# Expert phase run over the exact tile count with a short last turn, and the per-tile scale tables and hot masks moved within the Vector schedule

A Trainium2 kernel in raw Bass, reviewed for correctness before it was run.

## The reference

~~~python
import numpy as np
import jax
import jax.numpy as jnp
def _softmax(x, axis=-1):
    return jax.nn.softmax(x, axis=axis)
def _gelu(x):
    return jax.nn.gelu(x, approximate=True)
def _silu(x):
    return jax.nn.silu(x)
def _sigmoid(x):
    return jax.nn.sigmoid(x)
def _layernorm(x, axis=-1, eps=1e-05):
    m = jnp.mean(x, axis=axis, keepdims=True)
    v = jnp.var(x, axis=axis, keepdims=True)
    return (x - m) / jnp.sqrt(v + eps)
def _scatter_add(tgt, idx, src, axis=0):
    return tgt.at[idx].add(src)
def _segment_sum(src, seg, n):
    return jax.ops.segment_sum(src, seg, n)
kernel_name = 'mk_cond_resid_d1_seqx_r2_44c137'
def setup_inputs(seed: int=0):
    np.random.seed(seed)
    _w = jnp.asarray
    def _rec_inputs():
        import jax
        import jax.numpy as jnp
        _rk = jax.random.key(seed)
        x = 7.22e-05 + 1 * jax.random.normal(jax.random.fold_in(_rk, 1), (8, 512, 512), jnp.float32)
        _lenS = 512 - jax.random.randint(jax.random.fold_in(_rk, 7), (8,), 0, max(1, 512 // 4) + 1, jnp.int32)
        _lenS2 = 512 - jax.random.randint(jax.random.fold_in(_rk, 8), (8,), 0, max(1, 512 // 4) + 1, jnp.int32)
        cond_64 = -0.104238 + 1.01173 * jax.random.normal(jax.random.fold_in(_rk, 11), (8, 64), jnp.float32)
        return (x, cond_64)
    x, cond_64 = _rec_inputs()
    def _L0_cond_setup():
        import jax, jax.numpy as jnp
        import numpy as np
        B, S, H = (4, 1024, 512)
        E = 8
        M = 256
        K = 2
        N_SHARED = 2
        SM = M * N_SHARED
        G = 64
        GE_TEMP = 1.0
        ALPHA = 0.001
        SEQ_AUX = True
        NORM_TOPK = True
        COS_TEMP = 0.78
        CONS_ALPHA = 0.01
        LEAKY_SLOPE = 0.01
        EPS_COS = 1e-08
        def _leaky(x):
            return jnp.where(x >= 0, x, LEAKY_SLOPE * x)
        def _moe_forward(hidden_states, g, wt, wg, w_gate, w_up, w_down, sw_gate, sw_up, sw_down):
            b, s, h = hidden_states.shape
            x = hidden_states.reshape(-1, h)
            T = x.shape[0]
            logits_h = x @ wt.T
            logits_g = g @ wg.T
            logits_g = jnp.repeat(logits_g, s, axis=0)
            logits = (logits_h + logits_g / GE_TEMP) / (1.0 + 1.0 / GE_TEMP)
            scores = jax.nn.softmax(logits, axis=-1)
            topk_w, topk_idx = jax.lax.top_k(scores, K)
            if K > 1 and NORM_TOPK:
                topk_w = topk_w / (topk_w.sum(-1, keepdims=True) + 1e-20)
            onehot = jax.nn.one_hot(topk_idx.reshape(b, s * K), E, dtype=jnp.float32)
            ce = onehot.sum(1) / (s * K / E)
            aux_loss = (ce * scores.reshape(b, s, E).mean(1)).sum(1).mean() * ALPHA
            gp = _leaky(jnp.einsum('th,ehm->etm', x, w_gate))
            up = jnp.einsum('th,ehm->etm', x, w_up)
            y_all = jnp.einsum('etm,emh->eth', gp * up, w_down)
            y_sel = y_all[topk_idx, jnp.arange(T)[:, None], :]
            y = (y_sel * topk_w[..., None]).sum(1).reshape(b, s, h)
            p = _leaky(hidden_states @ sw_gate) * (hidden_states @ sw_up) @ sw_down
            y = y + p
            num = jnp.sum(y * p, -1)
            den = jnp.maximum(jnp.linalg.norm(y, axis=-1), EPS_COS) * jnp.maximum(jnp.linalg.norm(p, axis=-1), EPS_COS)
            closs = CONS_ALPHA * jnp.mean(num / den / (1.0 + COS_TEMP))
            return (y, aux_loss + closs)
        key = jax.random.key(seed)
        ks = jax.random.split(key, 12)
        sh = 1.0 / np.sqrt(H)
        sm = 1.0 / np.sqrt(M)
        ssm = 1.0 / np.sqrt(SM)
        sg = 1.0 / np.sqrt(G)
        return {'hidden_states': jax.random.normal(ks[0], (B, S, H), jnp.float32), 'g': jax.random.normal(ks[1], (B, G), jnp.float32), 'wt': jax.random.uniform(ks[2], (E, H), jnp.float32, -sh, sh), 'wg': jax.random.uniform(ks[3], (E, G), jnp.float32, -sg, sg), 'w_gate': jax.random.uniform(ks[4], (E, H, M), jnp.float32, -sh, sh), 'w_up': jax.random.uniform(ks[5], (E, H, M), jnp.float32, -sh, sh), 'w_down': jax.random.uniform(ks[6], (E, M, H), jnp.float32, -sm, sm), 'sw_gate': jax.random.uniform(ks[7], (H, SM), jnp.float32, -sh, sh), 'sw_up': jax.random.uniform(ks[8], (H, SM), jnp.float32, -sh, sh), 'sw_down': jax.random.uniform(ks[9], (SM, H), jnp.float32, -ssm, ssm)}
    _L0_cond_all = _L0_cond_setup()
    _L0_cond_in = {k: v for k, v in _L0_cond_all.items() if k in ('wt', 'wg', 'w_gate', 'w_up', 'w_down', 'sw_gate', 'sw_up', 'sw_down')}
    del _L0_cond_all
    return {'x': x, 'cond_64': cond_64, 'L0_cond_wt': _L0_cond_in['wt'], 'L0_cond_wg': _L0_cond_in['wg'], 'L0_cond_w_gate': _L0_cond_in['w_gate'], 'L0_cond_w_up': _L0_cond_in['w_up'], 'L0_cond_w_down': _L0_cond_in['w_down'], 'L0_cond_sw_gate': _L0_cond_in['sw_gate'], 'L0_cond_sw_up': _L0_cond_in['sw_up'], 'L0_cond_sw_down': _L0_cond_in['sw_down']}
def reference(x, cond_64, L0_cond_wt, L0_cond_wg, L0_cond_w_gate, L0_cond_w_up, L0_cond_w_down, L0_cond_sw_gate, L0_cond_sw_up, L0_cond_sw_down):
    import jax
    import jax.numpy as jnp
    def _L0_cond_ref(hidden_states, g, wt, wg, w_gate, w_up, w_down, sw_gate, sw_up, sw_down):
        import jax, jax.numpy as jnp
        import numpy as np
        B, S, H = (4, 1024, 512)
        E = 8
        M = 256
        K = 2
        N_SHARED = 2
        SM = M * N_SHARED
        G = 64
        GE_TEMP = 1.0
        ALPHA = 0.001
        SEQ_AUX = True
        NORM_TOPK = True
        COS_TEMP = 0.78
        CONS_ALPHA = 0.01
        LEAKY_SLOPE = 0.01
        EPS_COS = 1e-08
        def _leaky(x):
            return jnp.where(x >= 0, x, LEAKY_SLOPE * x)
        def _moe_forward(hidden_states, g, wt, wg, w_gate, w_up, w_down, sw_gate, sw_up, sw_down):
            b, s, h = hidden_states.shape
            x = hidden_states.reshape(-1, h)
            T = x.shape[0]
            logits_h = x @ wt.T
            logits_g = g @ wg.T
            logits_g = jnp.repeat(logits_g, s, axis=0)
            logits = (logits_h + logits_g / GE_TEMP) / (1.0 + 1.0 / GE_TEMP)
            scores = jax.nn.softmax(logits, axis=-1)
            topk_w, topk_idx = jax.lax.top_k(scores, K)
            if K > 1 and NORM_TOPK:
                topk_w = topk_w / (topk_w.sum(-1, keepdims=True) + 1e-20)
            onehot = jax.nn.one_hot(topk_idx.reshape(b, s * K), E, dtype=jnp.float32)
            ce = onehot.sum(1) / (s * K / E)
            aux_loss = (ce * scores.reshape(b, s, E).mean(1)).sum(1).mean() * ALPHA
            gp = _leaky(jnp.einsum('th,ehm->etm', x, w_gate))
            up = jnp.einsum('th,ehm->etm', x, w_up)
            y_all = jnp.einsum('etm,emh->eth', gp * up, w_down)
            y_sel = y_all[topk_idx, jnp.arange(T)[:, None], :]
            y = (y_sel * topk_w[..., None]).sum(1).reshape(b, s, h)
            p = _leaky(hidden_states @ sw_gate) * (hidden_states @ sw_up) @ sw_down
            y = y + p
            num = jnp.sum(y * p, -1)
            den = jnp.maximum(jnp.linalg.norm(y, axis=-1), EPS_COS) * jnp.maximum(jnp.linalg.norm(p, axis=-1), EPS_COS)
            closs = CONS_ALPHA * jnp.mean(num / den / (1.0 + COS_TEMP))
            return (y, aux_loss + closs)
        y, _ = _moe_forward(hidden_states, g, wt, wg, w_gate, w_up, w_down, sw_gate, sw_up, sw_down)
        return y
    x = x + _L0_cond_ref(x, cond_64, L0_cond_wt, L0_cond_wg, L0_cond_w_gate, L0_cond_w_up, L0_cond_w_down, L0_cond_sw_gate, L0_cond_sw_up, L0_cond_sw_down)
    return x
_drawn_inputs = setup_inputs
def setup_inputs(seed=0):
    import zlib
    import numpy as np
    out = dict(_drawn_inputs(seed))
    spreads = {}
    factors = {}
    for name, (base, spread) in spreads.items():
        noise = np.random.default_rng([zlib.crc32(name.encode()), seed]).standard_normal(out[name].shape)
        drawn = base * np.exp(spread * noise) if base else spread * noise
        out[name] = jnp.asarray(drawn.astype(out[name].dtype))
    for name, factor in factors.items():
        out[name] = (out[name] * factor).astype(out[name].dtype)
    return out
~~~

## The kernel before

This version passed the check below.

Parts that the change does not touch are left out, as marked.

~~~python
import concourse.bass as bass
from concourse import mybir
from contextlib import ExitStack
P = 128
T, H, NE, M, SM, G = 4096, 512, 8, 256, 512, 64
KH = H // P
KM = M // P
KS = SM // P
TOPK = 2
GT = 512
NG = T // GT
TPG = GT // P
NC = T // P
EARLY = 3
U = 4
TILES = -(-(T * TOPK // P + NE - 1) // U) * U
SLOPE = 0.01
SG, SU, SD, FIRST_E = 0, 1, 2, 3
CHUNKS = FIRST_E + 2 * NE
GU_PART = KH * 2 * M
DN_PART = KM * H
E_SIZE = 2 * (GU_PART + DN_PART)
STEP_CHUNKS = [[], [2], [3], [4], [5], [], [6], [7, 8], [11], [12, 13], [14, 15], [16]]
DOWN_CHUNKS = [[], [9, 10], [17, 18]]
LOADS = [[5, 6, 7, 8], [9, 10, 11, 12, 13], [14, 15, 16, 17, 18]]
ROOM_OF = {5: 2, 6: 3, 7: 4, 8: 5, 9: 6, 10: 7, 11: 8, 12: 9, 13: 10, 15: 11, 16: 13, 17: 12, 18: 15}
HOTS_STEP = 4
POOL_LEAKY = 2 * KS
C_ID, C_TRI, C_IOTA, C_REV, C_SCAN, C_TOK, C_W = 0, 128, 256, 384, 392, 648, 680
def moe_kernel(nc, x, xT, wtT, wgT, condT, w_gate, w_up, w_down, sw_gate, sw_up, sw_down, consts, out):
    F32, F32R, F16, BF16, I32 = (mybir.dt.float32, mybir.dt.float32r, mybir.dt.float16, mybir.dt.bfloat16,
                                 mybir.dt.int32)
    ALU, ACT, AX = mybir.AluOpType, mybir.ActivationFunctionType, mybir.AxisListType
# ... lines 34 to 36 left out
    with ctx:
        def sb(name, shape, dt=F32):
            return ctx.enter_context(nc.sbuf_tensor(name, shape, dt))
        def under(name, shape, dt):
            with nc.sbuf_tensor(name, shape, dt) as t:
                return t
        def sem(name):
            return ctx.enter_context(nc.semaphore(name))
        def sems(name, n):
            return [sem(f"{name}{i}") for i in range(n)]
        WIDE = EARLY
        X_TURN = 1
        assert U == KH
        YW = 2 * TPG
        YB = 4
        slot_rows = nc.dram_tensor("slot_rows", (TILES * P, H), F32, kind="Internal").ap()
# ... lines 53 to 92 left out
        X = CHUNKS
# ... lines 94 to 157 left out
        bank = [ctx.enter_context(nc.psum_tensor(f"bank{i}", [P, 512], F32)) for i in range(8)]
# ... lines 159 to 217 left out
        def _(sp):
            def load_chunk(n):
# ... lines 220 to 228 left out
                for dst, src in chunk_loads(n):
                    sp.dma_start(dst, src).then_inc(ch_in[n % 4], 16)
            sp.dma_start(wt_sb[:, :, :], wtT_v).then_inc(wt_in, 16)
            for j, g in enumerate(order):
# ... lines 233 to 246 left out
            load_chunk(SD)
            load_chunk(FIRST_E)
            load_chunk(FIRST_E + 1)
            sp.wait_ge(lo_ok, 2)
            sp.wait_ge(hi_ok, 2)
            for g in range(EARLY):
                if g < EARLY - 1:
                    sp.dma_start(acc[:, g * TPG:(g + 1) * TPG, :],
                                 x[g * GT:(g + 1) * GT, :].rearrange("(c p) h -> p c h", p=P)).then_inc(x_in, 16)
                sp.wait_ge(xhi_ok, g * KH + KH)
                sp.wait_ge(xlo_ok, g * KH + KH)
                if g < EARLY - 1:
                    sp.dma_start(xa, xT_v[:, :, (g + 1) * GT:(g + 2) * GT]).then_inc(xa_in, 16)
                else:
                    sp.dma_start(xa, x[g * GT:(g + 1) * GT, :].rearrange("(c p) h -> p c h", p=P)).then_inc(x_in, 16)
                for n in LOADS[g]:
                    load_chunk(n)
            sp.wait_ge(p_mm, EARLY * TPG)
            sp.dma_start(xa_late, xT_v[:, :, EARLY * GT:(EARLY + 1) * GT]).then_inc(xa_in, 16)
            with sp.Fori(0, TILES // U) as j:
                for b in range(U):
                    sp.wait_ge(ey_ok, j * U + (b + 1))
                    sp.dma_start(slot_rows[bass.ds((j * U + b) * P, P), :], ysb[:, b, :]).then_inc(y_out[b], 16)
            def late(g, first=False, last=False, first_old=None, q0=None):
                for t in range(TPG):
                    if not first:
                        sp.wait_ge(z_out[t], g * 16 - 16 * EARLY)
                    sp.dma_start(z[:, t, :], x[bass.ds((g * TPG + t) * P, P), :]).then_inc(z_in[t], 16)
                if not last:
                    sp.wait_ge(xhi_ok, g * KH + KH)
                    sp.wait_ge(xlo_ok, g * KH + KH)
                    sp.dma_start(xa_late, xT_v[:, :, bass.ds(g * GT + GT, GT)]).then_inc(xa_in, 16)
                if first_old is not None:
                    for o in range(TPG):
                        sp.wait_ge(comb_ok, q0 + 2 * (o + 1))
                        sp.dma_start(out[bass.ds((first_old + o) * P, P), :], acc[:, bass.ds(first_old + o, 1), :]
# ... lines 283 to 286 left out
            sp.wait_ge(ex_tr, TILES)
            late(EARLY, first=True, first_old=0, q0=0)
            with sp.Fori(EARLY + 1, EARLY + WIDE) as g:
                late(g, first_old=g * TPG - TPG * EARLY, q0=g * YW - YW * EARLY)
# ... lines 291 to 296 left out
        def _(pool):
            def times_token(k):
                pool.wait_ge(hots_ok, k + 1)
                nc.gpsimd.tensor_tensor(hot_v[k], hot_v[k], cst[:, C_TOK:C_TOK + NC].unsqueeze(2)
                                        .to_broadcast([P, NC, TILES]), ALU.mult).then_inc(tokens_ok, 1)
            def all_sum(n):
                pool.wait_ge(sq_ok, n + 1)
                nc.gpsimd.partition_all_reduce(sq_all[:, n:n + 1], squares[:, n:n + 1], P, bass.bass_isa.ReduceOp.add).then_inc(all_ok, 1)
            for n in (SG, SU):
                all_sum(n)
            pool.wait_ge(xsum_ok, 1)
            nc.gpsimd.partition_all_reduce(sq_all[:, X:X + 1], squares[:, X:X + 1], P, bass.bass_isa.ReduceOp.add).then_inc(xall_ok, 1)
            def sums(n):
                for q in squared(n):
                    pool.wait_ge(sq_ok, q)
                    nc.gpsimd.partition_all_reduce(sq_all[:, q:q + 1], squares[:, q:q + 1], P,
                                                   bass.bass_isa.ReduceOp.add).then_inc(all_ok, 1)
            for g in range(EARLY):
                for m in range(KS):
                    s = g * KS + m
                    if s < POOL_LEAKY:
                        pool.wait_ge(slope_ok, s + 1)
                        nc.gpsimd.tensor_tensor(gs[:, m % 2, :], gs[:, m % 2, :], sloped[:, m, :], ALU.subtract).then_inc(lg_ok, 1)
                    if HOTS_STEP <= s < HOTS_STEP + TOPK:
                        times_token(s - HOTS_STEP)
                    pool.wait_ge(hhi_ok, s + 1)
                    nc.gpsimd.tensor_tensor(ht_early[:, 1, m, :], gs[:, m % 2, :], ht_early[:, 0, m, :], ALU.subtract
                                            ).then_inc(hlo_ok, 1)
# ... lines 325 to 328 left out
            def index_x(i, b):
                nc.gpsimd.tensor_copy(idx_e[:, b:b + 1], slot_tok[:, bass.ds(i, 1)]).then_inc(eidx_ok, 1)
            def gather_x(b):
                nc.gpsimd.indirect_dma_start(out=xg[:, b, :], out_offset=None, in_=x,
                                             in_offset=bass.IndirectOffsetOnAxis(ap=idx_e[:, b:b + 1], axis=0)
                                             ).then_inc(xg_in[b], 16)
            def turn_x(j, b):
                i = j * U + b
                pool.wait_ge(ex_tr, i - (U - 2))
                pool.wait_ge(eidx_ok, i + 1)
                index_x(i + 1, (b + 1) % U)
                gather_x(b)
            pool.wait_ge(map_ok, 1)
            index_x(0, 0)
            pool.wait_ge(hi_ok, ROOM_OF[18] + 1)
            pool.wait_ge(lo_ok, ROOM_OF[18] + 1)
            for b in range(U - 1):
                if b == 2:
                    pool.wait_ge(hi_ok, CHUNKS)
                    pool.wait_ge(lo_ok, CHUNKS)
                pool.wait_ge(eidx_ok, b + 1)
                index_x(b + 1, b + 1)
                gather_x(b)
            turn_x(0, U - 1)
            with pool.Fori(1, TILES // U - 1) as j:
                for b in range(U):
                    turn_x(j, b)
            for b in range(U - 1):
                turn_x(TILES // U - 1, b)
            pool.wait_ge(ex_tr, TILES - U)
            pool.wait_ge(eidx_ok, TILES)
            gather_x(U - 1)
            def index_y(c, b):
                nc.gpsimd.tensor_copy(idx_c[:, b, :], pos[:, :, bass.ds(c, 1)].rearrange("p k o -> p (k o)")).then_inc(cidx_ok, 1)
            def gather_y(n, b):
                for k in range(TOPK):
                    nc.gpsimd.indirect_dma_start(out=yg[:, b, k, :], out_offset=None, in_=slot_rows,
                                                 in_offset=bass.IndirectOffsetOnAxis(ap=idx_c[:, n:n + 1, k:k + 1]
                                                                                     .rearrange("p n k -> p (n k)"), axis=0)
                                                 ).then_inc(yg_in[b], 16)
            def turn_y(q, n, c_next):
                if not isinstance(q, int) or q >= YB:
                    pool.wait_ge(comb_ok, q - (YB - 1))
                pool.wait_ge(cidx_ok, q + 1)
                index_y(c_next, (n + 1) % YW)
                gather_y(n, n % YB)
            def wide_order(g, old):
                return [c for t in range(TPG) for c in (g * TPG + t, old + t)] + [g * TPG + TPG]
            index_y(EARLY * TPG, 0)
            for b in range(U):
                pool.wait_ge(y_out[b], 16 * (TILES // U))
            tiles = wide_order(EARLY, 0)
            for n in range(YW):
                turn_y(n, n, tiles[n + 1])
            with pool.Fori(EARLY + 1, EARLY + WIDE) as g:
                tiles = wide_order(g, g * TPG - TPG * EARLY)
                for n in range(YW):
                    turn_y(g * YW + (n - YW * EARLY), n, tiles[n + 1])
            q0 = YW * WIDE
            for q in range(q0, NC - 1):
                turn_y(q, q % YW, (EARLY + WIDE) * TPG + q - q0 + 1)
            pool.wait_ge(comb_ok, NC - YB)
            pool.wait_ge(cidx_ok, NC)
            gather_y((NC - 1) % YW, (NC - 1) % YB)
        @block.scalar
        def _(act):
            A, C = nc.scalar.activation, ACT.Copy
# ... lines 396 to 431 left out
            def x_high(g):
# ... lines 433 to 439 left out
                for k in range(KH):
                    A(dst[:, 0, k, :], src[:, k, :], C, scale=scale[:, X:X + 1]).then_inc(xhi_ok, 1)
            def shared_gate(s, b, first=False):
                act.wait_ge(gu_mm, s + 1)
                if not first:
                    act.wait_ge(hlo_ok, s - 1)
                pool_leaky = isinstance(s, int) and s < POOL_LEAKY
                A(gs[:, b, :], ps_g[b][:, :], ACT.Relu if pool_leaky else C, scale=inv_sh[:, 0:1]).then_inc(gs_ok, 1)
                if pool_leaky:
                    A(sloped[:, s % KS, :], ps_g[b][:, :], ACT.Relu, scale=inv_sh[:, 2:3]).then_inc(slope_ok, 1)
# ... lines 450 to 469 left out
            def x_high_e(i, b):
                act.wait_ge(ex_tr, i + 1)
                A(xts[:, b, 0, :], ps_x[b][:, :], C, scale=scale[:, X:X + 1]).then_inc(exhi_ok, 1)
            def gate_out(i, b, first=False):
                act.wait_ge(eg_mm, i + 1)
                if not first:
                    act.wait_ge(hsq_ok, i - 1)
                A(ge[:, b, :], ps_gu[b][:, 0:M], C, scale=inv_gu[:, bass.ds(i, 1)]).then_inc(eg_ok, 1)
            def h_square(i, b, b4):
                act.wait_ge(eh_ok, i + 1)
                A(ge[:, b, :], he[:, b, :], ACT.Square, accum_out=h_sq[:, b4:b4 + 1]).then_inc(hsq_ok, 1)
            def h_high_e(i, b):
                act.wait_ge(eh_tr, i + 1)
                A(hts[:, b, 0, :], ps_h[b][:, 0:M], C).then_inc(ehhi_ok, 1)
            def y_rows(i, b, b4, stored):
                act.wait_ge(ey_mm, i + 1)
                if stored is not None:
                    act.wait_ge(y_out[b4], stored)
                A(ysb[:, b4, :], ps_y[b][:, :], C, scale=y_scale[:, b4:b4 + 1]).then_inc(ey_ok, 1)
            def turn(j, last=False):
                static = isinstance(j, int)
                for b in range(U):
                    i = j * U + b
                    gate_out(i, b % 2, first=static and i < 2)
                    if not (last and b >= U - 2):
                        x_high_e(i + 2, b % 2)
                    if not (static and i < 1):
                        h_high_e(i - 1, (b - 1) % 2)
                    h_square(i, b % 2, b)
                    if b >= 2:
                        y_rows(i - 2, b % 2, b - 2, None if static and j == 0 else j * 16)
                    elif not (static and j == 0):
                        y_rows(i - 2, b % 2, b + 2, None if static and j == 1 else j * 16 - 16)
                    if static and j == X_TURN:
                        if b == 0:
                            act.wait_ge(xa_in, EARLY * 16)
                        A(xhl_late[:, 0, b, :], xa_late[:, b, :], C, scale=scale[:, X:X + 1]).then_inc(xhi_ok, 1)
            x_high_e(0, 0)
            x_high_e(1, 1)
            act.wait_ge(tiles_ok, 1)
            turn(0)
            turn(1)
            with act.Fori(2, TILES // U - 1) as j:
                turn(j)
            turn(TILES // U - 1, last=True)
            h_high_e(TILES - 1, 1)
            for i in (TILES - 2, TILES - 1):
                y_rows(i, i % 2, i % U, 16 * (TILES // U - 1))
            act.wait_ge(hsq_ok, TILES)
            act.wait_ge(eh_ok, TILES)
            for m in range(KS):
                shared_gate(EARLY * KS + m, m % 2)
                h_high(EARLY * KS + m, m, ht_late)
            with act.Fori(EARLY + 1, NG) as g:
                x_high(g)
                for m in range(KS):
                    shared_gate(g * KS + m, m % 2)
                    h_high(g * KS + m, m, ht_late)
        @block.vector
        def _(dve):
# ... lines 530 to 536 left out
            V = nc.vector
# ... lines 538 to 542 left out
            def chunk_scale(n):
                dve.wait_ge(all_ok, n + 1 - (n > SD))
                c = slice(n, n + 1)
                power(sq_all[:, c], half_exp[:, c], scale[:, c], inv[:, c]).then_inc(scale_ok, 1)
            def chunk_low(n):
                v, hi, lo = chunk_parts(n)
# ... lines 549 to 553 left out
            def x_scale():
                dve.wait_ge(xsq_act, NG // 2)
                dve.wait_ge(xsq_dve, NG // 2)
                V.tensor_reduce(squares[:, X:X + 1], x_squares[:, :], AX.X, ALU.add).then_inc(xsum_ok, 1)
                dve.wait_ge(xall_ok, 1)
                then(power(sq_all[:, X:X + 1], half_exp[:, X:X + 1], scale[:, X:X + 1], inv[:, X:X + 1]))
                then(V.tensor_scalar(inv_sh[:, 0:2], inv[:, SG:SU + 1], inv[:, X:X + 1], None, ALU.mult))
                V.tensor_scalar(inv_sh[:, 2:3], inv_sh[:, 0:1], -SLOPE, None, ALU.mult).then_inc(xscale_ok, 1)
            for j, g in enumerate(order):
                if j % 2 == 0:
# ... lines 564 to 580 left out
                V.tensor_scalar(lt[:, j % 2, :], ps_lt[j % 2][0:NE, :], bias_sb[:, g:g + 1], 0.5,
                                ALU.add, ALU.mult).then_inc(lt_ok, 1)
                if j == 1:
                    chunk_scale(SG)
# ... lines 585 to 610 left out
            then(V.tensor_tensor(hot1, rev, bc(r1), ALU.is_equal))
            def second_choice():
                then(V.scalar_tensor_tensor(keep, hot1, -2.0, prob, ALU.mult, ALU.add))
                then(V.tensor_reduce(m2, keep, AX.X, ALU.max))
# ... lines 615 to 617 left out
                then(V.tensor_tensor(hot2, rev, bc(r2), ALU.is_equal))
                V.tensor_tensor(member[:, :, :], hot1, hot2, ALU.add).then_inc(member_ok, 1)
            end = etmp[:, 2]
            def weights():
                then(V.tensor_tensor(wsum, m1, m2, ALU.add))
                then(V.tensor_scalar(wsum, wsum, 1e-20, None, ALU.add))
# ... lines 624 to 648 left out
            def slots():
                for k, hot in enumerate((hot1, hot2)):
                    then(V.tensor_tensor(tmp, hot, rank, ALU.mult))
                    then(V.tensor_reduce(small[:, 8 + k], tmp, AX.X, ALU.add))
                then(V.tensor_copy(pos[:, :, :], small[:, 8:10, :]))
                V.tensor_scalar(row_i[:, 0:TOPK, :], pos[:, :, :], P - 1, None, ALU.bitwise_and)
                then(V.tensor_scalar(row_i[:, TOPK:2 * TOPK, :], pos[:, :, :], 7, None, ALU.logical_shift_right))
                then(V.tensor_copy(row_f[:, :, :], row_i[:, :, :]))
                tb = [P, TILES, NE]
                then(V.tensor_tensor(tile_cmp[:, :, :], end.unsqueeze(1).to_broadcast(tb),
                                     cst[:, C_IOTA:C_IOTA + TILES].unsqueeze(2).to_broadcast(tb), ALU.is_le))
                then(V.tensor_reduce(tile_f[:, :], tile_cmp[:, :, :], AX.X, ALU.add))
                then(V.tensor_scalar(tile_f[:, :], tile_f[:, :], float(NE - 1), None, ALU.min))
                V.tensor_copy(tile_exp[:, :], tile_f[0:1, :]).then_inc(route_ok, 1)
            def tile_hots():
                tb = [P, TILES, NE]
                then(V.tensor_tensor(tile_cmp[:, :, :], cst[:, C_IOTA:C_IOTA + NE].unsqueeze(1).to_broadcast(tb),
                                     tile_f[:, :].unsqueeze(2).to_broadcast(tb), ALU.is_equal))
            def tile_scales():
                tb = [P, TILES, NE]
                prod = gs_t[:, 0:TILES * NE].rearrange("p (t e) -> p t e", e=NE)
                dve.wait_ge(hlo_ok, EARLY * KS)
                igu = inv[:, FIRST_E:CHUNKS:2]
                idn = inv[:, FIRST_E + 1:CHUNKS:2]
                for src, dst in ((igu, inv_gu), (idn, inv_dn)):
                    then(V.tensor_tensor(prod, tile_cmp[:, :, :], src.unsqueeze(1).to_broadcast(tb), ALU.mult))
                    then(V.tensor_reduce(dst[:, :], prod, AX.X, ALU.add))
                V.tensor_scalar(inv_gu[:, :], inv_gu[:, :], inv[:, X:X + 1], None, ALU.mult).then_inc(tiles_ok, 1)
                dve.wait_ge(tiles_ok, 1)
            def hot_tiles(k):
                V.tensor_tensor(hot_v[k], cst[:, C_IOTA:C_IOTA + TILES].unsqueeze(1).to_broadcast([P, NC, TILES]),
                                row_f[:, TOPK + k].unsqueeze(2).to_broadcast([P, NC, TILES]), ALU.is_equal
                                ).then_inc(hots_ok, 1)
            def hot_rows(k):
                V.tensor_tensor(hot_row[:, k], cst[:, C_IOTA:C_IOTA + P].unsqueeze(1).to_broadcast([P, NC, P]),
                                row_f[:, k].unsqueeze(2).to_broadcast([P, NC, P]), ALU.is_equal).then_inc(rows_ok, 1)
            def shared_h(s, m, ht, chunks=()):
                b = m % 2
                g = gs[:, b, :]
                if not (isinstance(s, int) and s < POOL_LEAKY):
                    dve.wait_ge(gs_ok, s + 1)
                    V.scalar_tensor_tensor(g, g, SLOPE, g, ALU.mult, ALU.max).then_inc(lg_ok, 1)
# ... lines 691 to 696 left out
                    V.tensor_tensor(ht[:, 1, m, :], g, ht[:, 0, m, :], ALU.subtract).then_inc(hlo_ok, 1)
            def add_p(rows, g, t):
                dve.wait_ge(p_mm, g * TPG + (t + 1))
                V.tensor_tensor(rows, ps_p[t][:, :], rows, ALU.add).then_inc(p_ok, 1)
            def scales(chunks):
                for n in chunks:
                    if n != SD:
                        chunk_scale(n)
            def adds(g):
                dve.wait_ge(x_in, 16 * (g + 1))
                for t in range(TPG):
                    add_p(acc[:, g * TPG + t, :], g, t)
            behind = {0: [second_choice], 1: [weights], 5: [lambda: adds(0), lambda: hot_rows(0)], 6: [lambda: hot_rows(1)],
                      2 * KS: [lambda: adds(1), tile_hots]}
            for g in range(EARLY):
                for m in range(KS):
                    s = g * KS + m
                    if s == 2 * KS:
                        dve.wait_ge(map_mm, 1)
                        V.tensor_scalar(slot_tok[:, :], ps_map[:, 0:TILES], float(T // 2), None, ALU.add).then_inc(map_ok, 1)
                    if s == 2:
                        counts()
                    scales(STEP_CHUNKS[s])
                    shared_h(s, m, ht_early, STEP_CHUNKS[s])
                    for part in behind.get(s, ()):
                        part()
                if g + 1 < EARLY:
                    x_low(g + 1)
                if g == 0:
                    positions()
                    tiles_of_experts()
                    slots()
                    hot_tiles(0)
                    hot_tiles(1)
                chunks = DOWN_CHUNKS[g]
                scales(chunks[:1])
                for i, n in enumerate(chunks):
                    scales(chunks[i + 1:i + 2])
                    if n == CHUNKS - 1:
                        tile_scales()
                    chunk_low(n)
            def expert_h(i, b, b4, first, last=False):
                g, h = ge[:, b, :], he[:, b, :]
                dve.wait_ge(eg_ok, i + 1)
                V.scalar_tensor_tensor(g, g, SLOPE, g, ALU.mult, ALU.max).then_inc(elg_ok, 1)
                dve.wait_ge(elg_ok, i + 1)
                if not first:
                    dve.wait_ge(eh_tr, i - 1)
                V.scalar_tensor_tensor(h, ps_gu[b][:, M:2 * M], inv_gu[:, bass.ds(i, 1)], g, ALU.mult, ALU.mult
                                       ).then_inc(eh_ok, 1)
                if not last:
                    x_low_e(i + 2, b)
                c = slice(b4, b4 + 1)
                dve.wait_ge(hsq_ok, i + 1)
                V.tensor_scalar(h_exp[:, c], h_sq[:, c].bitcast(I32), 24, None, ALU.logical_shift_right).then_inc(hexp_ok, 1)
                dve.wait_ge(hexp_ok, i + 1)
                V.tensor_scalar(h_scale[:, c].bitcast(I32), h_exp[:, c], -TWO23, 204 * TWO23, ALU.mult, ALU.add
                                ).then_inc(hscale_ok, 1)
                V.tensor_scalar(h_inv[:, c].bitcast(I32), h_exp[:, c], TWO23, 50 * TWO23, ALU.mult, ALU.add
                                ).then_inc(hinv_ok, 1)
                dve.wait_ge(hscale_ok, i + 1)
                V.tensor_scalar(h, h, h_scale[:, c], None, ALU.mult).then_inc(hs_ok, 1)
                dve.wait_ge(hinv_ok, i + 1)
                V.tensor_tensor(y_scale[:, c], h_inv[:, c], inv_dn[:, bass.ds(i, 1)], ALU.mult).then_inc(yscale_ok, 1)
            def x_low_e(i, b):
                dve.wait_ge(exhi_ok, i + 1)
                V.scalar_tensor_tensor(xts[:, b, 1, :], ps_x[b][:, :], scale[:, X:X + 1], xts[:, b, 0, :],
                                       ALU.mult, ALU.subtract).then_inc(exlo_ok, 1)
            def h_low_e(i, b):
                dve.wait_ge(ehhi_ok, i + 1)
                V.tensor_tensor(hts[:, b, 1, :], ps_h[b][:, 0:M], hts[:, b, 0, :], ALU.subtract).then_inc(ehlo_ok, 1)
            x_low_e(0, 0)
            x_low_e(1, 1)
            adds(EARLY - 1)
            for i in range(U * (X_TURN + 1)):
                b = i % U
                if i >= U:
                    dve.wait_ge(ey_ok, i - 3)
                expert_h(i, b % 2, b, i < 2)
                if i >= 1:
                    h_low_e(i - 1, (b - 1) % 2)
                if i >= U * X_TURN:
                    dve.wait_ge(xhi_ok, EARLY * KH + b + 1)
                    V.scalar_tensor_tensor(xhl_late[:, 1, b, :], xa_late[:, b, :], scale[:, X:X + 1], xhl_late[:, 0, b, :],
                                           ALU.mult, ALU.subtract).then_inc(xlo_ok, 1)
            with dve.Fori(X_TURN + 1, TILES // U - 1) as j:
                for b in range(U):
                    dve.wait_ge(ey_ok, j * U + (b - 3))
                    expert_h(j * U + b, b % 2, b, False)
                    h_low_e(j * U + (b - 1), (b - 1) % 2)
            for b in range(U):
                i = TILES - U + b
                dve.wait_ge(ey_ok, i - 3)
                expert_h(i, b % 2, b, False, last=b >= U - 2)
                h_low_e(i - 1, (b - 1) % 2)
            h_low_e(TILES - 1, 1)
            def combine(rows, c, q, b, turns):
                dve.wait_ge(yg_in[b], turns * 32)
                V.scalar_tensor_tensor(rows, yg[:, b, 0, :], wts[:, 0, bass.ds(c, 1)], rows, ALU.mult, ALU.add
                                       ).then_inc(half_ok, 1)
                dve.wait_ge(half_ok, q + 1)
                return V.scalar_tensor_tensor(rows, yg[:, b, 1, :], wts[:, 1, bass.ds(c, 1)], rows, ALU.mult, ALU.add
                                              ).then_inc(comb_ok, 1)
            def late(g, q0, first_old=None):
                per = 2 if first_old is not None else 1
                n = 0
                for m in range(KS):
                    shared_h(g * KS + m, m, ht_late)
                    if m == KS - 1 and not (isinstance(g, int) and g == NG - 1):
                        x_low(g + 1)
                    for _ in range((0, per, per, 2 * per)[m]):
# ... lines 808 to 826 left out
        def _(pe):
            mm = nc.tensor.matmul
            ident = cst[:, C_ID:C_ID + P]
            PASSES = ((0, 0), (0, 1), (1, 0))
            pe.wait_ge(wt_in, 16)
            def logits_tr(j):
                pe.wait_ge(lt_ok, j + 1)
                for t in range(TPG):
                    c = order[j] * TPG + t
                    last = nc.tensor.transpose(ps_log[:, c * NE:(c + 1) * NE], lt[:, j % 2, t * P:(t + 1) * P],
                                               ident[0:NE, 0:NE])
                last.then_inc(log_tr, 1)
            for j, g in enumerate(order):
                if j:
# ... lines 841 to 843 left out
                for k in range(KH):
                    if j == 0:
                        pe.wait_ge(x1_in[k], 16)
                    last = mm(ps_lt[j % 2][0:NE, :], wt_sb[:, k, :], x_router(g)[:, k * GT:(k + 1) * GT],
                              start=k == 0, stop=k == KH - 1)
                last.then_inc(lt_mm, 1)
                if j == 0:
                    pe.wait_ge(cst_in, 48)
                    mm(ps_bias[0:NE, 0:NG], wg_sb[:, :], cond_sb[:, :], start=True, stop=True).then_inc(bias_mm, 1)
                if j >= 1:
                    logits_tr(j - 1)
            logits_tr(NG - 1)
            def gate_up(s, m, g, first=False):
                b = m % 2
                xhl = xhl_early if early(g) else xhl_late
                if not first:
                    pe.wait_ge(h_ok, s - 1)
                for which, ps in ((0, ps_g), (1, ps_u)):
                    n = 0
                    for k in range(KH):
                        if m == 0 and which == 0:
                            pe.wait_ge(xlo_ok, g * KH + (k + 1))
                        for wp, xp in PASSES:
                            last = mm(ps[b][:, :], swgu[:, which, wp, k, m * P:(m + 1) * P], xhl[:, xp, k, :],
                                      start=n == 0, stop=n == 3 * KH - 1)
                            n += 1
                last.then_inc(gu_mm, 1)
            def down(g, ahead_of_last=None):
                ht = ht_early if early(g) else ht_late
                for m in range(KS):
# ... lines 874 to 876 left out
                    for t in range(TPG):
# ... lines 878 to 884 left out
                        if m == KS - 1:
                            last.then_inc(p_mm, 1)
            def slot_map():
                pe.wait_ge(rows_ok, TOPK)
                pe.wait_ge(tokens_ok, TOPK)
                pe.wait_ge(h_ok, 2 * KS)
                n = 0
                for k in range(TOPK):
                    for c in range(NC):
                        last = mm(ps_map[:, 0:TILES], hot_row[:, k, c, :], hot_v[k][:, c, :],
                                  start=n == 0, stop=n == TOPK * NC - 1)
                        n += 1
                last.then_inc(map_mm, 1)
            pe.wait_ge(lo_ok, 2)
            for g in range(EARLY):
                for m in range(KS):
# ... lines 901 to 904 left out
                    if s == 2:
# ... lines 906 to 908 left out
                        mm(ps_rank[:, 0:NC * NE], tri[:, :], mem, start=True, stop=True)
                        mm(ps_cnt[:, 0:NC * NE], ones[:, :], mem, start=True, stop=True).then_inc(rank_mm, 1)
                if g == 0:
                    pe.wait_ge(lo_ok, SD + 1)
                down(g, slot_map if g == 1 else None)
            def x_tr(i, b, b4, turn):
                pe.wait_ge(xg_in[b4], turn)
                for k in range(KH):
                    last = nc.tensor.transpose(ps_x[b][:, k * P:(k + 1) * P], xg[:, b4, k * P:(k + 1) * P], ident)
                last.then_inc(ex_tr, 1)
            def expert_gate_up(i, b, first, e):
                pe.wait_ge(exlo_ok, i + 1)
                if not first:
                    pe.wait_ge(eh_ok, i - 1)
                n = 0
                for wp in range(2):
                    for k in range(KH):
                        w = wexp16[:, bass.ds(e * E_SIZE + (wp * GU_PART + k * 2 * M), 2 * M)]
                        for xp in range(2 - wp):
                            last = mm(ps_gu[b][:, :], xts[:, b, xp, k * P:(k + 1) * P], w, start=n == 0, stop=n == 3 * KH - 1)
                            n += 1
                last.then_inc(eg_mm, 1)
            def h_tr(i, b):
                pe.wait_ge(hs_ok, i + 1)
                for m in range(KM):
                    last = nc.tensor.transpose(ps_h[b][:, m * P:(m + 1) * P], he[:, b, m * P:(m + 1) * P], ident)
                last.then_inc(eh_tr, 1)
            def expert_down(i, b, first, e):
                pe.wait_ge(ehlo_ok, i + 1)
                pe.wait_ge(yscale_ok, i + 1)
                if not first:
                    pe.wait_ge(ey_ok, i - 1)
                n = 0
                for wp in range(2):
                    for m in range(KM):
                        w = wexp16[:, bass.ds(e * E_SIZE + (2 * GU_PART + wp * DN_PART + m * H), H)]
                        for hp in range(2 - wp):
                            last = mm(ps_y[b][:, :], hts[:, b, hp, m * P:(m + 1) * P], w, start=n == 0, stop=n == 3 * KM - 1)
                            n += 1
                last.then_inc(ey_mm, 1)
            def expert(i):
                return nc.tensor.value_load(tile_exp[0:1, bass.ds(i, 1)], min_val=0, max_val=NE - 1)
            pe.wait_ge(route_ok, 1)
            x_tr(0, 0, 0, 16)
            x_tr(1, 1, 1, 16)
            def turn(j, last=False):
                static = isinstance(j, int)
                for b in range(U):
                    i = j * U + b
                    expert_gate_up(i, b % 2, static and i < 2, expert(i))
                    if b < U - 2:
                        x_tr(i + 2, b % 2, b + 2, j * 16 + 16)
                    elif not last:
                        x_tr(i + 2, b % 2, b + 2 - U, j * 16 + 32)
                    if static and i == 1:
                        pe.wait_ge(p_ok, EARLY * TPG)
                    if not (static and i < 1):
                        h_tr(i - 1, (b - 1) % 2)
                    if not (static and i < 2):
                        expert_down(i - 2, b % 2, static and i < 4, expert(i - 2))
            turn(0)
            with pe.Fori(1, TILES // U - 1) as j:
                turn(j)
            turn(TILES // U - 1, last=True)
            pe.wait_ge(eh_ok, TILES - 1)
            gate_up(EARLY * KS, 0, EARLY)
            h_tr(TILES - 1, 1)
            for i in (TILES - 2, TILES - 1):
                expert_down(i, i % 2, False, expert(i))
            pe.wait_ge(eh_ok, TILES)
            for m in range(1, KS):
                gate_up(EARLY * KS + m, m, EARLY)
            pe.wait_ge(ey_ok, TILES)
            down(EARLY)
            with pe.Fori(EARLY + 1, NG) as g:
                for m in range(KS):
                    gate_up(g * KS + m, m, g)
                down(g)
def kernel(**inputs):
    import numpy as np
    import concourse.bacc as bacc
    from concourse.bass_utils import run_bass_kernel_spmd
    def lay(a):
# ... lines 992 to 1011 left out
    args = [nc.dram_tensor(n, a.shape, mybir.dt.from_np(a.dtype), kind="ExternalInput").ap() for n, a in arrays.items()]
    args.append(nc.dram_tensor("out_dram", (T, H), mybir.dt.float32, kind="ExternalOutput").ap())
# ... lines 1014 to 1017 left out
~~~

## The change

The change drops the tile that was only there to round the count up to a multiple of four, so the expert phase runs 71 tiles as seventeen full turns and one turn of three. Loops, slot numbers, parities and semaphore thresholds on all five engines are rewritten in terms of `TURNS` and `LAST`. On the Vector engine, the gate/up half of the per-tile scale table is computed as soon as chunk 17 has its scale, and the down half after chunk 18's scale, so that Scalar can start the expert phase earlier. `hot_tiles(1)` moves behind step 4 to take work off the path after group 0.

~~~diff
--- before.py
+++ after.py
@@ -12,9 +12,11 @@
 TPG = GT // P
 NC = T // P
 EARLY = 3
 U = 4
-TILES = -(-(T * TOPK // P + NE - 1) // U) * U
+TILES = T * TOPK // P + NE - 1
+TURNS = -(-TILES // U)
+LAST = TILES - (TURNS - 1) * U
 SLOPE = 0.01
 SG, SU, SD, FIRST_E = 0, 1, 2, 3
 CHUNKS = FIRST_E + 2 * NE
 GU_PART = KH * 2 * M
@@ -262,12 +264,15 @@
                 for n in LOADS[g]:
                     load_chunk(n)
             sp.wait_ge(p_mm, EARLY * TPG)
             sp.dma_start(xa_late, xT_v[:, :, EARLY * GT:(EARLY + 1) * GT]).then_inc(xa_in, 16)
-            with sp.Fori(0, TILES // U) as j:
-                for b in range(U):
+            def store_rows(j, tiles):
+                for b in range(tiles):
                     sp.wait_ge(ey_ok, j * U + (b + 1))
                     sp.dma_start(slot_rows[bass.ds((j * U + b) * P, P), :], ysb[:, b, :]).then_inc(y_out[b], 16)
+            with sp.Fori(0, TURNS - 1) as j:
+                store_rows(j, U)
+            store_rows(TURNS - 1, LAST)
             def late(g, first=False, last=False, first_old=None, q0=None):
                 for t in range(TPG):
                     if not first:
                         sp.wait_ge(z_out[t], g * 16 - 16 * EARLY)
@@ -349,16 +354,16 @@
                 pool.wait_ge(eidx_ok, b + 1)
                 index_x(b + 1, b + 1)
                 gather_x(b)
             turn_x(0, U - 1)
-            with pool.Fori(1, TILES // U - 1) as j:
+            with pool.Fori(1, TURNS - 1) as j:
                 for b in range(U):
                     turn_x(j, b)
-            for b in range(U - 1):
-                turn_x(TILES // U - 1, b)
+            for b in range(LAST - 1):
+                turn_x(TURNS - 1, b)
             pool.wait_ge(ex_tr, TILES - U)
             pool.wait_ge(eidx_ok, TILES)
-            gather_x(U - 1)
+            gather_x(LAST - 1)
             def index_y(c, b):
                 nc.gpsimd.tensor_copy(idx_c[:, b, :], pos[:, :, bass.ds(c, 1)].rearrange("p k o -> p (k o)")).then_inc(cidx_ok, 1)
             def gather_y(n, b):
                 for k in range(TOPK):
@@ -375,9 +380,9 @@
             def wide_order(g, old):
                 return [c for t in range(TPG) for c in (g * TPG + t, old + t)] + [g * TPG + TPG]
             index_y(EARLY * TPG, 0)
             for b in range(U):
-                pool.wait_ge(y_out[b], 16 * (TILES // U))
+                pool.wait_ge(y_out[b], 16 * (TURNS - (b >= LAST)))
             tiles = wide_order(EARLY, 0)
             for n in range(YW):
                 turn_y(n, n, tiles[n + 1])
             with pool.Fori(EARLY + 1, EARLY + WIDE) as g:
@@ -487,12 +492,12 @@
                     act.wait_ge(y_out[b4], stored)
                 A(ysb[:, b4, :], ps_y[b][:, :], C, scale=y_scale[:, b4:b4 + 1]).then_inc(ey_ok, 1)
             def turn(j, last=False):
                 static = isinstance(j, int)
-                for b in range(U):
+                for b in range(LAST if last else U):
                     i = j * U + b
                     gate_out(i, b % 2, first=static and i < 2)
-                    if not (last and b >= U - 2):
+                    if not (last and b >= LAST - 2):
                         x_high_e(i + 2, b % 2)
                     if not (static and i < 1):
                         h_high_e(i - 1, (b - 1) % 2)
                     h_square(i, b % 2, b)
@@ -508,14 +513,14 @@
             x_high_e(1, 1)
             act.wait_ge(tiles_ok, 1)
             turn(0)
             turn(1)
-            with act.Fori(2, TILES // U - 1) as j:
+            with act.Fori(2, TURNS - 1) as j:
                 turn(j)
-            turn(TILES // U - 1, last=True)
-            h_high_e(TILES - 1, 1)
+            turn(TURNS - 1, last=True)
+            h_high_e(TILES - 1, (TILES - 1) % 2)
             for i in (TILES - 2, TILES - 1):
-                y_rows(i, i % 2, i % U, 16 * (TILES // U - 1))
+                y_rows(i, i % 2, i % U, 16 * (i // U))
             act.wait_ge(hsq_ok, TILES)
             act.wait_ge(eh_ok, TILES)
             for m in range(KS):
                 shared_gate(EARLY * KS + m, m % 2)
@@ -663,19 +668,17 @@
             def tile_hots():
                 tb = [P, TILES, NE]
                 then(V.tensor_tensor(tile_cmp[:, :, :], cst[:, C_IOTA:C_IOTA + NE].unsqueeze(1).to_broadcast(tb),
                                      tile_f[:, :].unsqueeze(2).to_broadcast(tb), ALU.is_equal))
-            def tile_scales():
+            def tile_scales(down):
                 tb = [P, TILES, NE]
                 prod = gs_t[:, 0:TILES * NE].rearrange("p (t e) -> p t e", e=NE)
                 dve.wait_ge(hlo_ok, EARLY * KS)
-                igu = inv[:, FIRST_E:CHUNKS:2]
-                idn = inv[:, FIRST_E + 1:CHUNKS:2]
-                for src, dst in ((igu, inv_gu), (idn, inv_dn)):
-                    then(V.tensor_tensor(prod, tile_cmp[:, :, :], src.unsqueeze(1).to_broadcast(tb), ALU.mult))
-                    then(V.tensor_reduce(dst[:, :], prod, AX.X, ALU.add))
-                V.tensor_scalar(inv_gu[:, :], inv_gu[:, :], inv[:, X:X + 1], None, ALU.mult).then_inc(tiles_ok, 1)
-                dve.wait_ge(tiles_ok, 1)
+                src, dst = inv[:, FIRST_E + down:CHUNKS:2], (inv_gu, inv_dn)[down]
+                then(V.tensor_tensor(prod, tile_cmp[:, :, :], src.unsqueeze(1).to_broadcast(tb), ALU.mult))
+                then(V.tensor_reduce(dst[:, :], prod, AX.X, ALU.add))
+                if not down:
+                    V.tensor_scalar(inv_gu[:, :], inv_gu[:, :], inv[:, X:X + 1], None, ALU.mult).then_inc(tiles_ok, 1)
             def hot_tiles(k):
                 V.tensor_tensor(hot_v[k], cst[:, C_IOTA:C_IOTA + TILES].unsqueeze(1).to_broadcast([P, NC, TILES]),
                                 row_f[:, TOPK + k].unsqueeze(2).to_broadcast([P, NC, TILES]), ALU.is_equal
                                 ).then_inc(hots_ok, 1)
@@ -705,9 +708,9 @@
             def adds(g):
                 dve.wait_ge(x_in, 16 * (g + 1))
                 for t in range(TPG):
                     add_p(acc[:, g * TPG + t, :], g, t)
-            behind = {0: [second_choice], 1: [weights], 5: [lambda: adds(0), lambda: hot_rows(0)], 6: [lambda: hot_rows(1)],
+            behind = {0: [second_choice], 1: [weights], 4: [lambda: hot_tiles(1)], 5: [lambda: adds(0), lambda: hot_rows(0)], 6: [lambda: hot_rows(1)],
                       2 * KS: [lambda: adds(1), tile_hots]}
             for g in range(EARLY):
                 for m in range(KS):
                     s = g * KS + m
@@ -726,16 +729,18 @@
                     positions()
                     tiles_of_experts()
                     slots()
                     hot_tiles(0)
-                    hot_tiles(1)
                 chunks = DOWN_CHUNKS[g]
                 scales(chunks[:1])
                 for i, n in enumerate(chunks):
+                    if n == CHUNKS - 2:
+                        tile_scales(0)
                     scales(chunks[i + 1:i + 2])
-                    if n == CHUNKS - 1:
-                        tile_scales()
+                    if n == CHUNKS - 2:
+                        tile_scales(1)
                     chunk_low(n)
+            dve.wait_ge(tiles_ok, 1)
             def expert_h(i, b, b4, first, last=False):
                 g, h = ge[:, b, :], he[:, b, :]
                 dve.wait_ge(eg_ok, i + 1)
                 V.scalar_tensor_tensor(g, g, SLOPE, g, ALU.mult, ALU.max).then_inc(elg_ok, 1)
@@ -778,19 +783,19 @@
                 if i >= U * X_TURN:
                     dve.wait_ge(xhi_ok, EARLY * KH + b + 1)
                     V.scalar_tensor_tensor(xhl_late[:, 1, b, :], xa_late[:, b, :], scale[:, X:X + 1], xhl_late[:, 0, b, :],
                                            ALU.mult, ALU.subtract).then_inc(xlo_ok, 1)
-            with dve.Fori(X_TURN + 1, TILES // U - 1) as j:
+            with dve.Fori(X_TURN + 1, TURNS - 1) as j:
                 for b in range(U):
                     dve.wait_ge(ey_ok, j * U + (b - 3))
                     expert_h(j * U + b, b % 2, b, False)
                     h_low_e(j * U + (b - 1), (b - 1) % 2)
-            for b in range(U):
-                i = TILES - U + b
+            for b in range(LAST):
+                i = TILES - LAST + b
                 dve.wait_ge(ey_ok, i - 3)
-                expert_h(i, b % 2, b, False, last=b >= U - 2)
+                expert_h(i, b % 2, b, False, last=b >= LAST - 2)
                 h_low_e(i - 1, (b - 1) % 2)
-            h_low_e(TILES - 1, 1)
+            h_low_e(TILES - 1, (TILES - 1) % 2)
             def combine(rows, c, q, b, turns):
                 dve.wait_ge(yg_in[b], turns * 32)
                 V.scalar_tensor_tensor(rows, yg[:, b, 0, :], wts[:, 0, bass.ds(c, 1)], rows, ALU.mult, ALU.add
                                        ).then_inc(half_ok, 1)
@@ -952,31 +957,28 @@
             x_tr(0, 0, 0, 16)
             x_tr(1, 1, 1, 16)
             def turn(j, last=False):
                 static = isinstance(j, int)
-                for b in range(U):
+                for b in range(LAST if last else U):
                     i = j * U + b
                     expert_gate_up(i, b % 2, static and i < 2, expert(i))
-                    if b < U - 2:
-                        x_tr(i + 2, b % 2, b + 2, j * 16 + 16)
-                    elif not last:
-                        x_tr(i + 2, b % 2, b + 2 - U, j * 16 + 32)
+                    if not (last and b >= LAST - 2):
+                        x_tr(i + 2, b % 2, (b + 2) % U, j * 16 + (16 if b < U - 2 else 32))
                     if static and i == 1:
                         pe.wait_ge(p_ok, EARLY * TPG)
                     if not (static and i < 1):
                         h_tr(i - 1, (b - 1) % 2)
                     if not (static and i < 2):
                         expert_down(i - 2, b % 2, static and i < 4, expert(i - 2))
             turn(0)
-            with pe.Fori(1, TILES // U - 1) as j:
+            with pe.Fori(1, TURNS - 1) as j:
                 turn(j)
-            turn(TILES // U - 1, last=True)
-            pe.wait_ge(eh_ok, TILES - 1)
+            turn(TURNS - 1, last=True)
+            pe.wait_ge(eh_ok, TILES)
             gate_up(EARLY * KS, 0, EARLY)
-            h_tr(TILES - 1, 1)
+            h_tr(TILES - 1, (TILES - 1) % 2)
             for i in (TILES - 2, TILES - 1):
                 expert_down(i, i % 2, False, expert(i))
-            pe.wait_ge(eh_ok, TILES)
             for m in range(1, KS):
                 gate_up(EARLY * KS + m, m, EARLY)
             pe.wait_ge(ey_ok, TILES)
             down(EARLY)
~~~

## The check

The check is the build for the chip, then a run in the instruction-level simulator with its race detector on. The run must end, and the outputs must be finite and agree with the reference within bounds. The ways it can end:

A. it passes
B. a data race: two accesses to the same memory (SBUF, PSUM or DRAM) that nothing orders, a PSUM bank conflict among them
C. a semaphore race: a wait that different increments can meet, or an increment or clear that is not ordered with a wait and can change what the wait sees
D. deadlock or hang: instructions wait on each other for ever, whether the build finds the cycle, the simulator stops, or the run times out
E. NaN or inf turns up in an output or on the way
F. wrong values: finite, but they differ from the reference by more than the check allows
G. a read of memory that was never written or still holds another tile's data, or an access out of bounds
H. the build refuses the kernel: no space, an operand or instruction that the hardware rules do not allow, or a check of the builder such as low-precision accumulation
I. the chip stops the program with an error

## The review, before the run

Constants: `TILES` = 64 + 7 = 71, `TURNS` = 18, `LAST` = 3. With eight experts, the sum of ceil(n_e/128) is at most 71, so `slot_rows` is large enough.

**Short last turn**
- SP stores tiles 0–67 in the loop and 68–70 after it. `y_out[0..2]` reach 18·16 and `y_out[3]` reaches 17·16. Pool waits for `16 * (TURNS - (b >= LAST))`, which matches.
- Pool gathers 68 and 69 by `turn_x`, then 70 into slot 2. That slot last held tile 66, whose transpose makes `ex_tr` 67, which is `TILES - U`. Index copies total 71, matching `eidx_ok`.
- PE's last `x_tr` is tile 70: slot 2, turn 17·16+16 = 288, the eighteenth gather into that slot. Tiles 68 and 69 also use 288, from turn 16.
- Scalar's `y_rows` for 69 and 70 wait `16 * (i // U)` = 272, so tiles 65 and 66 are stored. Tile 68 waits 272 on `y_out[0]`, and 66 and 67 wait 256. All are right.
- DVE's last turn covers 68–70, and `x_low_e(70)` is issued only at b = 0. The closing `h_low_e` and `h_high_e` use parity 0, matching PE's `h_tr(TILES - 1, (TILES - 1) % 2)`.

**PSUM at the tail:** the last tile now has parity 0, so the late `gate_up` into bank pair 0 needs all 71 tiles read. `pe.wait_ge(eh_ok, TILES)` now comes first. It cannot deadlock: `expert_h(70)` needs `eh_tr` ≥ 69 and `ey_ok` ≥ 67, both already on their way.

**`hot_tiles(1)` at step 4:** Pool's `times_token(1)` runs at step 5 and waits `hots_ok` ≥ 2. DVE's visible step 4 work needs nothing from Pool's step 5. The live range of `hot_v[1]` only shrinks. Rows of 71 two-byte elements remain element-aligned.

**Scale tables, the place of least trust.** For g = 2 the chunks are [17, 18]. The DVE order is now:
1. `chunk_scale(17)`, ending in `power(... inv[:, c]).then_inc(scale_ok, 1)`;
2. `tile_scales(0)`: `dve.wait_ge(hlo_ok, EARLY * KS)`, then a `tensor_tensor` reading `inv[:, FIRST_E:CHUNKS:2]`, columns 3, 5, …, 17;
3. `chunk_scale(18)`;
4. `tile_scales(1)`, reading columns 4, …, 18.

Column 17 is written by the work just ahead of its reader. The increment goes to `scale_ok`, which DVE does not wait on here. `hlo_ok` 12 comes from Pool's subtract for step 11 and says nothing about `power(17)`. Column 18 has the same gap in step 4.

The earlier order was covered. Before column 17 was read came `chunk_scale(18)` and `chunk_low(17)`. Before column 18 was read came two `then(...)` waits on later DVE operations in the first half of the table. Splitting the function removed both covers.

Being on one engine does not order the pair. The Trainium skill's "VectorE: DVE Perf Modes" says that the pipeline drain does not make a same-engine read-after-write safe and that a semaphore is needed. The kernel follows that rule elsewhere: `then(...)`, `hexp_ok`, `half_ok`, and `tiles_ok` waited by DVE itself. The one escape is the unseen body of `power`: it would have to wait for the `inv` write internally and return a different operation. The analogous `h_exp`/`h_scale`/`h_inv` code writes the inverse last.

**Rest of that function:** `prod` is rewritten only after its reduce is waited. `inv_gu` is published by `tiles_ok`. DVE's own wait on it now stands before `expert_h`. `inv_dn` is covered by `then`.

A simulator running the engine in order may well give right values, so the detector should object first.

Chances: A 17%, B 73%, C 2%, D 3%, E 0.5%, F 2%, G 1%, H 1%, I 0.5%.

Forecast: B

## The result

The version failed with a data race.

~~~text
RaceCondition: Single-core race (core 0)
READ(inv) without proper synchronization with prior op WRITE(inv) which is DVE instruction #178, but this READ is only synchronized with DVE instructions through #176.
Prior Instruction I-1709 : DVE TensorScalarPtr out=[dt.int32@inv_set+17:[[20, 128], [1, 1]]] in=[dt.int32@half_exp_set+17:[[20, 128], [1, 1]], 8388608, 419430400] op0=AluOpType.mult reverse0=False op1=AluOpType.add reverse1=False apply_transpose=False is_tensor_scalar_addr=False is_scalar_tensor_tensor=False is_tensor_tensor_scan=False negate_second_output=False  update:S[scale_ok]++1
Current Instruction I-1711 : DVE TensorTensor wait:S[hlo_ok]>=12 out=[dt.float32@gs_t_set:[[1024, 128], [1, 568]]] in=[dt.float32@tile_cmp_set:[[568, 128], [1, 568]], dt.float32@inv_set+3:[[20, 128], [0, 71], [2, 8]]] op=AluOpType.mult  update:S[r_step]++1
~~~

## The repair

A later version passed the same check. Against the failing version:

~~~diff
--- before.py
+++ after.py
@@ -668,18 +668,19 @@
             def tile_hots():
                 tb = [P, TILES, NE]
                 then(V.tensor_tensor(tile_cmp[:, :, :], cst[:, C_IOTA:C_IOTA + NE].unsqueeze(1).to_broadcast(tb),
                                      tile_f[:, :].unsqueeze(2).to_broadcast(tb), ALU.is_equal))
             def tile_scales(down):
                 tb = [P, TILES, NE]
                 prod = gs_t[:, 0:TILES * NE].rearrange("p (t e) -> p t e", e=NE)
                 dve.wait_ge(hlo_ok, EARLY * KS)
                 src, dst = inv[:, FIRST_E + down:CHUNKS:2], (inv_gu, inv_dn)[down]
+                dve.wait_ge(scale_ok, CHUNKS - 2 + down)
                 then(V.tensor_tensor(prod, tile_cmp[:, :, :], src.unsqueeze(1).to_broadcast(tb), ALU.mult))
                 then(V.tensor_reduce(dst[:, :], prod, AX.X, ALU.add))
                 if not down:
                     V.tensor_scalar(inv_gu[:, :], inv_gu[:, :], inv[:, X:X + 1], None, ALU.mult).then_inc(tiles_ok, 1)
             def hot_tiles(k):
                 V.tensor_tensor(hot_v[k], cst[:, C_IOTA:C_IOTA + TILES].unsqueeze(1).to_broadcast([P, NC, TILES]),
                                 row_f[:, TOPK + k].unsqueeze(2).to_broadcast([P, NC, TILES]), ALU.is_equal
                                 ).then_inc(hots_ok, 1)
             def hot_rows(k):
~~~

## Why

**The fault.** In group 2 the chunk list is `[17, 18]`, and `CHUNKS` is 3 + 16 = 19. At n = 17 the Vector engine has just run `scales(chunks[:1])`, which is `chunk_scale(17)`, and the new code calls `tile_scales(0)` at once.

`chunk_scale` ends in `power(sq_all[:, c], half_exp[:, c], scale[:, c], inv[:, c]).then_inc(scale_ok, 1)`. The message shows the instruction that carries this increment. I-1709 reads `half_exp` column 17 and writes `inv` at `inv_set+17`, and its update is `S[scale_ok]++1`.

The next Vector access to `inv` is I-1711, the `tensor_tensor` of `tile_scales(0)`. Its input is `inv_set+3` with `[0, 71], [2, 8]`: columns 3, 5, …, 17, repeated for 71 tiles. The eighth column is the one I-1709 writes.

The only wait in front of it is `dve.wait_ge(hlo_ok, EARLY * KS)`, printed as `wait:S[hlo_ok]>=12`. Pool's twelve early subtracts raise that count, and they do not depend on `power(17)`. The write is Vector instruction #178, and the read is known to follow Vector instructions only through #176. No wait on `scale_ok` stands between the two, so the pair is unordered although both run on one engine.

**Why the earlier version passed.** There the whole table was built at n = 18. Between the write of column 17 and its read stood `chunk_scale(18)` and `chunk_low(17)`. Column 18 was read only in the second half, after two `then(...)` steps issued later than its write. No wait in that function was on `scale_ok`. Column 18 was covered at the latest by the `then(...)` steps; column 17 had to be covered by waits inside `chunk_scale(18)` or `chunk_low(17)`, whose code is partly left out. Splitting the function and moving its first half forward removed both covers.

**The second gap.** `tile_scales(1)` follows `chunk_scale(18)` directly and reads columns 4, …, 18. By the code it has the same gap on column 18. The tool stopped at the first pair, so no run shows the second.

**The repair.** It is one line: `dve.wait_ge(scale_ok, CHUNKS - 2 + down)`. It asks for 17 with `down` = 0 and for 18 with `down` = 1.

`scales` skips `SD`, so the increments come from chunks 0 and 1 and from 3 onward. Chunk 17 brings the count to 2 + 15 = 17, and chunk 18 brings it to 18. The shift in `all_ok, n + 1 - (n > SD)` is the same one. Each threshold is therefore met exactly when the newest column that the half reads has been written, and the earlier columns come before it in the count.

This is a cure and not a silencing: the wait is on the completion of the writing instruction itself. It stands inside the function, before the read, so it closes both halves.

The repair touches nothing else. The 71-tile loops, `hot_tiles(1)` at step 4 and the later `dve.wait_ge(tiles_ok, 1)` are unchanged in a version that passed, so they had no part in the failure.

**What is not settled.** The body of `power` is left out, so what #176 and #177 are is not shown. It is also not shown whether the failing version's values would have been right with the detector off.

## On a chip

It could do harm: the Trainium skill's page "VectorE: DVE Perf Modes" reports stale same-engine reads after a write when no semaphore stands between two consecutive Vector operations. By the code, columns 17 and 18 belong to expert 7, so a stale finite value is multiplied by zero in other experts' tiles and would matter only in expert 7's own; a stale NaN or inf could spoil any tile. No run on a chip is shown, so how long the stale window would last here is open.

## The review in hindsight

The forecast and the cause were both right. The deciding step was to list what stands between the write of `inv` column 17 and its first reader after the move, and to find only `hlo_ok`: "says nothing about `power(17)`". The review also named the work that stood between write and read in the earlier order.

It left one escape open, that `power` might wait for its `inv` write and return a different operation. The message closes it: I-1709, the `inv` write, carries the `scale_ok` increment. The analogy with `h_exp`/`h_scale`/`h_inv` pointed the right way.

One small claim was not backed by a printed line. "Rows of 71 two-byte elements remain element-aligned" takes a dtype for `hot_v` whose declaration is left out. It did not bear on the forecast.

## What to carry to other kernels

When a block is split or moved earlier on its own engine, list for each operand the last instruction that wrote it and the wait that proves this write complete. A wait on another engine's counter does not count unless that counter depends on the write, and neither does program order on the Vector engine. A block that was safe only because of waits on other work in between needs, once that work is gone, an explicit drain or a wait that depends on the write, for example one on the producer's semaphore. Count its threshold from the increments that are really issued, leaving out skipped items.
